# A change to a kernel

A Trainium2 kernel in Tile. Each change is traced through the code before it is run; then its result is given, and at the end why.

## The inputs

From the reference program:

~~~python
kernel_name = 'mk_seq_postln_d2_jaxref_r4_2a3e0e'
~~~

The reference program's inputs, by name, type and shape:

~~~text
L0_attn_x: float32 [8, 512, 256]
L0_attn_Wq: float32 [256, 256]
L0_attn_Wk: float32 [256, 256]
L0_attn_Wv: float32 [256, 256]
L0_attn_Wo: float32 [256, 256]
L0_ffn_w_red: float32 [256, 16]
L0_ffn_wg: float32 [8, 16]
L0_ffn_W1: float32 [8, 256, 512]
L0_ffn_b1: float32 [8, 512]
L0_ffn_W2: float32 [8, 512, 256]
L0_ffn_b2: float32 [8, 256]
L1_attn_qkv_w: float32 [256, 768]
L1_attn_qkv_b: float32 [768]
L1_attn_rq_w: float32 [256, 64]
L1_attn_rq_b: float32 [64]
L1_attn_rkv_w: float32 [256, 128]
L1_attn_rkv_b: float32 [128]
L1_attn_rout_w: float32 [64, 256]
L1_attn_rout_b: float32 [256]
L1_attn_out_w: float32 [256, 256]
L1_attn_out_b: float32 [256]
L1_attn_gl_w: float32 [16, 1]
L1_attn_gr_w: float32 [16, 1]
L1_ffn_ln_g: float32 [256]
L1_ffn_ln_b: float32 [256]
L1_ffn_bn_g: float32 [256]
L1_ffn_bn_b: float32 [256]
L1_ffn_bn_mean: float32 [256]
L1_ffn_bn_var: float32 [256]
L1_ffn_Wr: float32 [256, 8]
L1_ffn_br: float32 [8]
L1_ffn_W_down: float32 [8, 256, 64]
L1_ffn_b_down: float32 [8, 64]
L1_ffn_W_up: float32 [8, 64, 256]
L1_ffn_b_up: float32 [8, 256]
~~~

## The kernel

This version passes the check below. Parts that the changes do not touch are left out, as marked.

~~~python
from contextlib import ExitStack
import numpy as np
import concourse.bass as bass
import concourse.tile as tile
from concourse import mybir
from concourse.masks import make_identity
from concourse._compat import with_exitstack
F32 = mybir.dt.float32
BF16 = mybir.dt.bfloat16
I32 = mybir.dt.int32
AF = mybir.ActivationFunctionType
ALU = mybir.AluOpType
AX = mybir.AxisListType
PSUM = bass.MemoryType.PSUM
P = 128
S = 512
NT = S // P
D = 256
NC = D // P
HD = 16
E = 8
HID = 512
NHC = HID // P
B = 8
T = B * S
NSLOT = T // P + E - 1
NFULL = -(-((B - 1) * S - E * (P - 1)) // P)
NEARLY = E
LD = 64
NLAT = 64
LH = 4
FH = 64
EPS = 1e-5
BIG = 1.0e30
QSCALE = 0.25
SHIFT = 40.0
ORDERED = {
# ... lines 38 to 42 left out
SHAREB = 1.0
@with_exitstack
def postln_d2_kernel(ctx: ExitStack, tc: tile.TileContext, a, out):
    nc = tc.nc
    nb = a["x"].shape[0]
    assert nb == B
    const = ctx.enter_context(tc.tile_pool(name="const", bufs=1))
    wts = ctx.enter_context(tc.tile_pool(name="wts", bufs=1))
    tok = ctx.enter_context(tc.tile_pool(name="tok", bufs=4))
    feat = ctx.enter_context(tc.tile_pool(name="feat", bufs=4))
    tmp = ctx.enter_context(tc.tile_pool(name="tmp", bufs=4))
    ppool = ctx.enter_context(tc.tile_pool(name="ppool", bufs=4))
    qkp = ctx.enter_context(tc.tile_pool(name="qkp", bufs=3))
    evp = ctx.enter_context(tc.tile_pool(name="evp", bufs=2))
    junkp = ctx.enter_context(tc.tile_pool(name="junkp", bufs=1))
    rowp = ctx.enter_context(tc.tile_pool(name="rowp", bufs=4))
    hotp = ctx.enter_context(tc.tile_pool(name="hotp", bufs=1))
    dram = ctx.enter_context(tc.tile_pool(name="dram", bufs=2, space=bass.MemoryType.DRAM))
    small = ctx.enter_context(tc.tile_pool(name="small", bufs=2))
    ps_s = ctx.enter_context(tc.tile_pool(name="ps_s", bufs=3, space=PSUM))
    ps_w = ctx.enter_context(tc.tile_pool(name="ps_w", bufs=2, space=PSUM))
    ps_v = ctx.enter_context(tc.tile_pool(name="ps_v", bufs=1, space=PSUM))
    ps_f = ctx.enter_context(tc.tile_pool(name="ps_f", bufs=2, space=PSUM))
    def bank_s():
        return ps_s.tile([P, S], F32, tag="s", name="bank_s")
    def bank_w():
        return ps_w.tile([P, S], F32, tag="w", name="bank_w")
    def bank_v():
        return ps_v.tile([P, S], F32, tag="v", name="bank_v")
    def bank_f():
        return ps_f.tile([P, S], F32, tag="f", name="bank_f")
    def load(shape, src, name, eng=None, pool=wts):
        t = pool.tile(shape, F32, tag=name, name=name)
        (eng or nc.sync).dma_start(t, src)
        return t
    def rows(ap):
        return ap.rearrange("(c p) n -> p c n", p=P)
    def column(ap):
        return ap.rearrange("(c p) -> p c", p=P)
    def spread(ap, n):
        return ap.unsqueeze(0).to_broadcast([P, n])
    def tokens(ap):
        return ap.rearrange("(t p) d -> p t d", p=P)
    ident = const.tile([P, P], F32, tag="ident", name="ident")
    make_identity(nc, ident)
    def load_x(b):
        t = tok.tile([P, NT, D + 1], F32, tag="k", name="x_sb")
        nc.sync.dma_start(t[:, :, 0:D], tokens(a["x"][b]))
        return t
    x_next = load_x(0)
    wqkv0 = wts.tile([P, NC, 3 * D], F32, tag="wqkv", name="wqkv0")
    wq0, wk0, wv0 = (wqkv0[:, :, i * D : (i + 1) * D] for i in range(3))
    nc.sync.dma_start(wq0, rows(a["wqT"]))
    nc.scalar.dma_start(wk0, rows(a["wkT"]))
    rot = load([P, P], a["c_rot"], "rot")
    def lasting(name):
        return rowp.tile([P, 2 * (D + 1)], F32, tag="row", name=name)
    cos, sin, maskc = (lasting(name)[:, 0:S] for name in ("cos", "sin", "maskc"))
    nc.scalar.dma_start(cos, a["c_cos"])
    nc.sync.dma_start(sin, a["c_sin"])
    nc.scalar.dma_start(wv0, rows(a["wvT"]))
    pm = load([P, 4], a["c_pm"], "pm")
    nc.scalar.dma_start(maskc, a["c_maskc"])
    wo0 = load([P, NC, D], rows(a["woT"]), "wo")
    wred = load([P, NC, HD], rows(a["w_red"]), "wred", nc.scalar)
    wg = load([E, HD], a["wg"], "wg")
    iota8 = load([P, E], a["c_iota8"], "iota8", nc.scalar)
# ... lines 110 to 124 left out
    neghalf = const.tile([P, 1], F32, tag="neghalf", name="neghalf")
    nc.gpsimd.memset(neghalf, -0.5)
    vps = []
    for i in range(2):
        vp = const.tile([P, NT, D // HD, 2 * HD], F32, tag=f"vp{i}", name=f"vp{i}")
# ... lines 130 to 132 left out
    for g in range(2):
        mx = const.tile([P, NT, 4, 2 * HD], F32, tag=f"mx{g}", name=f"mx{g}")
# ... lines 135 to 137 left out
    zero = const.tile([32, 64], F32, tag="zero", name="zero")
    nc.gpsimd.memset(zero, 0.0)
    den_d, rec_d = [], []
    for i in range(2):
        den_d.append(dram.tile([2, 4, S], F32, tag=f"den{i}", name=f"den{i}", bufs=1))
        rec = dram.tile([2, 4, 2, S], F32, tag=f"rec{i}", name=f"rec{i}", bufs=1)
        for par in range(2):
            nc.sync.dma_start(
                rec[par, :, 1 - par, :].rearrange("s (h k) -> s h k", k=64), zero
            )
        rec_d.append(rec)
    ones = const.tile([P, P], F32, tag="ones", name="ones")
    nc.gpsimd.memset(ones, 1.0)
    base = const.tile([P, B * NT + 1, E], F32, tag="base", name="base")
    nc.gpsimd.memset(base[:, 0, :], 0.0)
    lists = const.tile([P, NC, P], F32, tag="lists", name="lists")
    nc.gpsimd.memset(lists, 0.0)
    iotab = const.tile([P, P], BF16, tag="iotab", name="iotab")
    places = tmp.tile([P, S], F32, tag="t", name="places")[:, 0:P]
    nc.scalar.dma_start(places, a["c_iotak"])
    nc.vector.tensor_copy(iotab, places)
    iotac = const.tile([P, NC * P], BF16, tag="iotac", name="iotac")
    for i in range(NC):
        nc.vector.tensor_scalar(
            iotac[:, i * P : (i + 1) * P], places, float(i * P - E), None, ALU.add
        )
    x1d = dram.tile([T, D + 1], F32, tag="x1d", name="x1d", bufs=1)
    x2d = dram.tile([T + NSLOT * P, D], F32, tag="x2d", name="x2d", bufs=1)
    def rsqrt_eps(dst, src, n):
        nc.gpsimd.tensor_scalar(dst, src, EPS, 1.0, ALU.add, ALU.mult)
        nc.gpsimd.tensor_tensor(dst, dst, neghalf.to_broadcast([P, n]), ALU.pow)
    waiting = []
    queue = []
    rest = {}
    units = [0]
    debt = [0.0]
    turn = [0]
    def later(units, fn):
        waiting.append([units, fn])
    def step(gen):
        try:
            cost = next(gen)
        except StopIteration:
            queue.remove(gen)
            return
        if isinstance(cost, tuple):
            cost, n = cost
            rest[gen] = units[0] + n
        debt[0] -= cost
    def other(share):
        for w in list(waiting):
            w[0] -= 1
            if w[0] <= 0:
                waiting.remove(w)
                w[1]()
        units[0] += 1
        debt[0] = min(debt[0] + share, 2.0 * share)
        while debt[0] > 0:
            awake = [gen for gen in queue if rest.get(gen, 0) <= units[0]]
            if not awake:
                break
            turn[0] ^= 1
            step(awake[turn[0] % min(2, len(awake))])
    def finish(gen, seq, what):
        while what not in seq:
            step(gen)
    def drain():
        while waiting or queue:
            while waiting:
                waiting.pop(0)[1]()
            if queue:
                step(queue[0])
        debt[0] = 0.0
    def to_features(src, dst):
        for c in range(NC):
            pt = bank_f()
            for t in range(NT):
                nc.tensor.transpose(
                    pt[:, t * P : (t + 1) * P], src[:, t, c * P : (c + 1) * P], ident
                )
            nc.scalar.copy(dst[:, c, :], pt)
            yield (0.8, 1) if c == NC - 1 else 0.8
    def project_T(dst_ps, w, col, xT, m=P):
        for kc in range(NC):
            nc.tensor.matmul(
                dst_ps, w[:, kc, col : col + m], xT[:, kc, :],
                start=(kc == 0), stop=(kc == NC - 1),
            )
    def statistics(x):
        mv = small.tile([P, NT, 2], F32, tag="mv", name="mv")
        for t in range(NT):
            st = small.tile([P, 6], F32, tag="st", name="st", bufs=4)
            nc.vector.bn_stats(st, x[:, t, :])
            nc.vector.bn_aggr(mv[:, t, :], st)
            if t == 1:
                yield 1.2
        return mv[:, :, 0], mv[:, :, 1]
    def apply(dst, src, rs, nm):
        for t in range(NT):
            nc.scalar.activation(
                dst[:, t, :], src[:, t, :], AF.Identity, bias=nm[:, t : t + 1],
                scale=rs[:, t : t + 1],
            )
            if t % 2 == 1:
                yield 1.2, 1
    def negated_mean(nm, mean, rs):
        nc.gpsimd.tensor_tensor(nm, mean, rs, ALU.mult)
        nc.gpsimd.tensor_scalar(nm, nm, -1.0, 1.0, ALU.mult, ALU.mult)
    def layernorm(dst, src, eps=None):
        mean, var = yield from statistics(src)
        rs = small.tile([P, NT], F32, tag="rs", name="rs")
        nm = small.tile([P, NT], F32, tag="nm", name="nm")
        if eps is None:
            rsqrt_eps(rs, var, NT)
        else:
            nc.gpsimd.tensor_tensor(rs, var, eps, ALU.add)
            nc.gpsimd.tensor_tensor(rs, rs, neghalf.to_broadcast([P, NT]), ALU.pow)
        negated_mean(nm, mean, rs)
        yield 1.2, 1
        yield from apply(dst, src, rs, nm)
    def layernorm_twice(dst, src, factor):
        mean, var = yield from statistics(src)
        rs = small.tile([P, NT], F32, tag="rs", name="rs")
        nm = small.tile([P, NT], F32, tag="nm", name="nm")
        rsqrt_eps(rs, var, NT)
        nc.gpsimd.tensor_tensor(nm, var, rs, ALU.mult)
        nc.gpsimd.tensor_tensor(nm, nm, rs, ALU.mult)
        rsqrt_eps(factor, nm, NT)
        nc.gpsimd.tensor_tensor(rs, factor, rs, ALU.mult)
        negated_mean(nm, mean, rs)
        yield 1.2, 2
        yield from apply(dst, src, rs, nm)
# ... lines 270 to 285 left out
    def scores(lay, top, low, u):
        products, banks = [], []
        for side, work in enumerate((top, low)):
            if work is None:
                continue
            seq, g, unit = work
            qk, par = seq["qk"][g // 2], g % 2
            pair = u if side == 0 else 1 - u
            mine = [bank_s() if side == 0 else bank_w() for _ in range(2)]
            banks.append(mine)
            at = 0
            for i, t in enumerate(unit):
                x0, nx = lay["keys" if side == 0 else "queries"][t]
                for j in range(2):
                    st = slice(64 * pair + 32 * j, 64 * pair + 32 * j + 32)
                    products.append((
                        i, mine[j][:, at : at + nx], qk[st, side, par, t * P : (t + 1) * P],
                        qk[st, 1 - side, par, x0 : x0 + nx],
                    ))
                at += nx
# ... lines 306 to 309 left out
        if top is not None:
# ... lines 311 to 314 left out
            for qt in unit:
                nk = lay["keys"][qt][1]
                for j in range(2):
                    junk = junkp.tile([P, S], BF16, tag="junk", name="junk")
# ... lines 319 to 329 left out
        pT = ppool.tile([P, 2, S], F32, tag="p", name="pT")
# ... lines 331 to 337 left out
    def take_max(seq, g):
        c, par = g // 2, g % 2
        mt = bank_f()
        for qt in range(NT):
            nc.tensor.transpose(
                mt[:, qt * P : (qt + 1) * P], mxs[par][:, qt].rearrange("p s r -> p (s r)"), ident
            )
        q = seq["qk"][c][:, 0, par, :]
        nc.vector.scalar_tensor_tensor(q, mt, -1.0, q, ALU.mult, ALU.add)
    def weighted(lay, seq, g, unit, pts, av):
        c, par = g // 2, g % 2
        at = 0
        for kt in unit:
            q0, nq = lay["queries"][kt]
            for s in range(4):
                nc.tensor.matmul(
                    av[32 * s : 32 * s + 32, q0 : q0 + nq],
                    seq["values"][:, kt, 8 * c + 2 * s + par, :], pts[s // 2][:, s % 2, at : at + nq],
                    start=(kt == 0), stop=(kt == lay["last"]), skip_group_check=True,
                )
            at += nq
    def normalise(lay, seq, c, ev):
        den, rec = den_d[c], rec_d[c]
        for par in range(2):
            nc.sync.dma_start(den[par], ev[16 * (1 - par) :: 32, par, :])
        dn = small.tile([64, 64], F32, tag="dn", name="dn")
        nc.sync.dma_start(dn, den.rearrange("p s (h k) -> (p s h) k", k=64))
        parts = []
        def reciprocals():
            rc = evp.tile([P, 2, S], F32, tag="rc", name="rc", bufs=1)
            parts.append(rc)
            nc.vector.tensor_scalar(dn, dn, 1e-30, lay["double"], ALU.max, ALU.mult)
            nc.vector.reciprocal(dn, dn)
            for par in range(2):
                nc.sync.dma_start(
                    rec[par, :, par, :].rearrange("s (h k) -> s h k", k=64),
                    dn[32 * par : 32 * par + 32, :],
                )
                nc.sync.dma_start(
                    rc[:, par, :],
                    rec[par].rearrange("s z q -> (s z) q").unsqueeze(1).to_broadcast([8, 16, S]),
                )
            later(4, product)
        def product():
            rc = parts[0]
            nc.gpsimd.tensor_tensor(ev[:, 0, :], ev[:, 0, :], rc[:, 0, :], ALU.mult)
            nc.vector.tensor_tensor(ev[:, 1, :], ev[:, 1, :], rc[:, 1, :], ALU.mult)
            later(1, total)
        def total():
            o = seq["oT"][:, c, :]
            if lay["bias"] is None:
                nc.vector.tensor_tensor(o, ev[:, 0, :], ev[:, 1, :], ALU.add)
            else:
                nc.vector.scalar_tensor_tensor(
                    o, ev[:, 0, :], lay["bias"][:, c : c + 1], ev[:, 1, :], ALU.add, ALU.add
                )
                nc.vector.memset(o[:, 0:1], 0.0)
            seq["done"] += 1
        later(5, reciprocals)
    def attention(lay, seqs, prepare, conclude, share):
        groups = [(b, g) for b in range(nb) for g in range(4)]
        def begin(b):
            seqs[b] = {"done": 0, "group": 0}
            gen = prepare(b, seqs[b])
            queue.append(gen)
            return gen
        nu = len(lay["k_units"])
        steps = [(n, k) for n in range(len(groups)) for k in range(nu)]
        ready, ending = {}, {}
        def start():
            ready[0] = begin(0)
        def end(b):
            ending[b] = conclude(b, seqs[b])
            queue.append(ending[b])
        def maxima(i):
            if i >= len(steps):
                return None
            n, k = steps[i]
            b, g = groups[n]
            finish(ready[b], seqs[b], "scores")
            return seqs[b], g, lay["q_units"][k]
        late = []
        def products():
            seq, g, unit, pts, av = late.pop()
            weighted(lay, seq, g, unit, pts, av)
            if unit is not lay["k_units"][-1]:
                return
            if g % 2 == 0:
                seq["ev"] = evp.tile([P, 2, S], F32, tag="ev", name="ev")
            nc.scalar.copy(seq["ev"][:, g % 2, :], av)
            if g % 2 == 1:
                normalise(lay, seq, g // 2, seq["ev"])
        def first():
            for i in range(nu + 1):
                for u in range(2):
                    scores(lay, maxima(i), None, u)
                    yield
            take_max(seqs[0], 0)
        def follow():
            for i, (n, k) in enumerate(steps):
                advance(i, n, k)
            products()
            if lay["third"]:
                drain()
            end(nb - 1)
        def advance(i, n, k):
            b, g = groups[n]
            seq = seqs[b]
            if k == 0 and g == 0:
                if b + 1 < nb:
                    ready[b + 1] = begin(b + 1)
                if b > 0:
                    end(b - 1)
                seq["oT"] = feat.tile([P, NC, S], F32, tag="f", name="oT")
            seq["group"] = g
            unit = lay["k_units"][k]
            low = (seq, g, unit)
# ... lines 455 to 457 left out
            if late:
                products()
            if k == nu - 1 and n + 1 < len(groups):
                take_max(seqs[groups[n + 1][0]], groups[n + 1][1])
            pts[0] = scores(lay, maxima(i + nu + 1), low, 1)
# ... lines 463 to 483 left out
    def first_argmax(dl, oh, n):
        eq = small.tile([P, n, E], F32, tag="eq", name="eq")
        nc.vector.tensor_scalar(eq, dl, 0.0, None, ALU.is_equal)
        io = iota8.unsqueeze(1).to_broadcast([P, n, E])
        nc.vector.tensor_tensor(eq, eq, io, ALU.mult)
        mn = small.tile([P, n], F32, tag="mn", name="mn")
        nc.vector.tensor_reduce(mn, eq, AX.X, ALU.min)
        if oh is not None:
            nc.vector.tensor_tensor(oh, io, mn.unsqueeze(2).to_broadcast([P, n, E]), ALU.is_equal)
        return mn
    def indirect(out, out_index, in_, in_index):
        return nc.gpsimd.indirect_dma_start(
            out=out, in_=in_,
            out_offset=out_index if out_index is None else bass.IndirectOffsetOnAxis(ap=out_index, axis=0),
            in_offset=in_index if in_index is None else bass.IndirectOffsetOnAxis(ap=in_index, axis=0),
        )
    seqs0, seqs1 = {}, {}
    lay0 = {
        "last": 2, "third": False, "first": 0.6, "double": 1.0, "bias": None,
        "mask": lambda nk: maskc[:, S - nk :],
        "keys": [(0, (qt + 1) * P) for qt in range(NT)],
        "queries": [(kt * P, S - kt * P) for kt in range(NT)],
        "q_units": [(3,), (2, 0), (1,)], "k_units": [(0,), (1, 3), (2,)],
        "select": lambda unit, pT: [
            (pT[:, :, at : at + P], [[0, 2], [1, P]], 0, -1)
            for at in ((0, S - P) if len(unit) > 1 else (0,))
        ],
    }
    def layer0_prepare(b, seq):
        nonlocal x_next
        seq["rows"] = x_next
        x = seq["x"] = x_next[:, :, 0:D]
        if b + 1 < nb:
            x_next = load_x(b + 1)
        xT = feat.tile([P, NC, S], F32, tag="f", name="xT")
        yield from to_features(x, xT)
        seq["qk"] = []
        for c in range(NC):
            while c > 0 and b > 0 and seqs0[b - 1]["group"] < 2:
                yield 0.0, 1
            qk = qkp.tile([P, 2, 2, S], F32, tag="qk", name="qk")
            seq["qk"].append(qk)
            for j, (w, scale) in enumerate(((wq0, QSCALE), (wk0, 1.0))):
                ps = bank_f()
                project_T(ps, w, c * P, xT)
                raw = tmp.tile([P, S], F32, tag="t", name="raw")
                nc.scalar.activation(raw, ps, AF.Copy, scale=scale)
                rc = tmp.tile([P, S], F32, tag="t", name="rcos")
                nc.gpsimd.tensor_tensor(rc, raw, cos, ALU.mult)
                yield 1.8, 1
                rp = bank_f()
                nc.tensor.matmul(rp, rot, raw, start=True, stop=True)
                rs = tmp.tile([P, S], F32, tag="t", name="rsin")
                nc.vector.tensor_tensor(rs, rp, sin, ALU.mult)
                yield 0.9
                nc.vector.tensor_tensor(rs, rs, rc, ALU.add)
                for par in range(2):
                    if j == 0:
                        nc.gpsimd.tensor_scalar(
                            qk[:, j, par, :], rs, pm[:, par : par + 1], 1.0, ALU.mult, ALU.mult
                        )
                    else:
                        nc.gpsimd.tensor_scalar(
                            qk[:, j, par, :], rs, pm[:, par : par + 1], pm[:, 2 + par : 3 + par],
                            ALU.mult, ALU.add,
                        )
                yield 0.7
        seq["scores"] = True
        yield from values(vps[b % 2], wv0, 0, xT)
        seq["values"] = vps[b % 2]
    wgT = const.tile([HD, E], F32, tag="wgT", name="wgT")
    def router_rows():
        wgsq = small.tile([E, HD], F32, tag="wgsq", name="wgsq")
        nc.vector.tensor_tensor(wgsq, wg, wg, ALU.mult)
        wgn = small.tile([E, 1], F32, tag="wgn", name="wgn")
        nc.vector.tensor_reduce(wgn, wgsq, AX.X, ALU.add)
        half = small.tile([E, 1], F32, tag="half", name="half")
        nc.gpsimd.memset(half, 0.5)
        nc.gpsimd.tensor_tensor(wgn, wgn, half, ALU.pow)
        nc.vector.tensor_scalar(wgn, wgn, 1e-4, None, ALU.max)
        nc.vector.reciprocal(wgn, wgn)
        nc.vector.tensor_scalar(wgsq, wg, wgn, None, ALU.mult)
        wgps = bank_f()
        nc.tensor.transpose(wgps[0:HD, 0:E], wgsq, ident[0:E, 0:E])
        nc.vector.tensor_copy(wgT, wgps[0:HD, 0:E])
    def load_experts(b):
        for e in range(2 * b, min(2 * b + 2, E)):
            nc.sync.dma_start(w1[:, e], rows(a["W1"][e]))
            nc.sync.dma_start(w2[:, :, e, :], rows(a["W2"][e]))
    def layer0_conclude(b, seq):
        x1 = seq["x"]
        if b == 0:
            router_rows()
        while seq["done"] < NC:
            yield 0.0, 1
        yield from project_residual(seq["oT"], wo0, x1)
        yield from layernorm(x1, x1)
        load_experts(b)
        xT = feat.tile([P, NC, S], F32, tag="f", name="x1T")
        yield from to_features(x1, xT)
        xr = bank_f()
        project_T(xr[0:HD, :], wred, 0, xT, HD)
        xr_sb = tmp.tile([P, S], F32, tag="t", name="xr_sb")
        nc.scalar.copy(xr_sb[0:HD, :], xr[0:HD, :])
        yield 1.8, 1
        lg = bank_f()
        for t in range(NT):
            nc.tensor.matmul(
                lg[:, t * E : (t + 1) * E], xr_sb[0:HD, t * P : (t + 1) * P], wgT,
                start=True, stop=True,
            )
        lgv = lg[:, 0 : NT * E].rearrange("p (t e) -> p t e", e=E)
        mx = small.tile([P, NT], F32, tag="lmx", name="lmx")
        nc.vector.tensor_reduce(mx, lgv, AX.X, ALU.max)
        dl = small.tile([P, NT, E], F32, tag="dl", name="dl", bufs=1)
        nc.vector.tensor_tensor(dl, lgv, mx.unsqueeze(2).to_broadcast([P, NT, E]), ALU.subtract)
        ex = small.tile([P, NT, E], F32, tag="ex", name="ex", bufs=1)
        nc.scalar.activation(ex, dl, AF.Exp)
        oh = small.tile([P, NT, E], F32, tag="oh", name="oh")
        expert_of = first_argmax(dl, oh, NT)
        yield 1.2, 1
        den = small.tile([P, NT], F32, tag="rden", name="rden")
        nc.vector.tensor_reduce(den, ex, AX.X, ALU.add)
        nc.vector.reciprocal(seq["rows"][:, :, D], den)
        nc.sync.dma_start(tokens(x1d[b * S : (b + 1) * S, :]), seq["rows"])
        ohf = oh.rearrange("p t e -> p (t e)")
        rk = bank_f()
# ... lines 611 to 620 left out
        rank = small.tile([P, NT, E], F32, tag="rank", name="rank", bufs=1)
# ... lines 622 to 626 left out
        place = small.tile([P, NT], F32, tag="place", name="place")
        nc.vector.tensor_reduce(place, rank, AX.X, ALU.add)
        yield 1.3, 1
        ki = small.tile([P, NT], I32, tag="ki", name="ki")
        nc.vector.tensor_copy(ki, place)
        nc.vector.tensor_scalar(ki, ki, P - 1, None, ALU.bitwise_and)
        col = small.tile([P, NT], F32, tag="col", name="col")
        nc.vector.tensor_copy(col, ki)
        cell = small.tile([P, NT], F32, tag="cell", name="cell")
        nc.vector.tensor_tensor(cell, place, col, ALU.subtract)
        nc.vector.scalar_tensor_tensor(cell, cell, E / P, expert_of, ALU.mult, ALU.add)
        n = NC if (b + 1) * NT * E > P else 1
        for tt in range(NT // 2):
            hot = hotp.tile([P, 2, 4 * P], BF16, tag="hot", name="hot")
# ... lines 641 to 653 left out
            for c in range(n):
                for i in range(2):
                    for k in range(2):
                        nc.tensor.matmul(
                            lt[:, c * P : (c + 1) * P], hot[:, i, (2 + c) * P : (3 + c) * P],
                            hot[:, i, k * P : (k + 1) * P], start=(i == 0 and k == 0),
                            stop=(i == 1 and k == 1), skip_group_check=True,
                        )
            lv = lists.rearrange("p c k -> p (c k)")[:, 0 : n * P]
            nc.vector.tensor_tensor(lv, lt[:, 0 : n * P], lv, ALU.add)
            yield 0.8
        if b + 1 >= nb - 1:
            yield from layer0_listing(b + 1 - (nb - 1))
    listed = {}
    early = const.tile([P, NC], F32, tag="early", name="early")
    chosen = const.tile([P, NC], F32, tag="chosen", name="chosen")
    def layer0_listing(stage):
        first = stage * NFULL
        n = NSLOT - NFULL if stage else NFULL
        def of_cells(ap, name):
            both = small.tile([P, E], F32, tag="both", name="both")
            nc.vector.tensor_tensor(both, ce, ap, ALU.mult)
            one = small.tile([P, 1], F32, tag=name, name=name)
            nc.vector.tensor_reduce(one, both, AX.X, ALU.add)
            return one
        count = of_cells(base[:, B * NT if stage else (B - 1) * NT, :], "count")
        can = small.tile([P, NC], F32, tag="can", name="can")
        nc.vector.tensor_scalar(can, bounds[:, 1 - stage, :], count, None, ALU.is_lt)
        if stage == 0:
            before = of_cells(base[:, B // 2 * NT, :], "before")
            nc.vector.tensor_scalar(early, bounds[:, 0, :], before, None, ALU.is_lt)
        else:
            nc.vector.tensor_tensor(can, can, chosen, ALU.subtract)
        m = small.tile([P, 2, 2, NC], F32, tag="m", name="m")
# ... lines 688 to 700 left out
        sl = small.tile([P, 2, NC], F32, tag="sl", name="sl")
# ... lines 702 to 704 left out
        slot = small.tile([P, NC], F32, tag="slot", name="slot")
# ... lines 706 to 708 left out
        sel = small.tile([P, NC, n], F32, tag="sel", name="sel", bufs=1)
# ... lines 710 to 714 left out
        at = bank_f()
        for i, m in ((0, P), (1, 1)):
            for c in range(NC):
                nc.tensor.matmul(
                    at[0:m, i * P : i * P + n], ecell if i else lists[:, c, :], sel[:, c, :],
                    start=(c == 0), stop=(c == NC - 1), skip_group_check=True,
                )
        gi = const.tile([P, n], I32, tag=f"gi{stage}", name=f"gi{stage}")
        nc.vector.tensor_scalar(gi, at[:, 0:n], -1.0, 0.0, ALU.add, ALU.max)
        no = small.tile([P, n], F32, tag="no", name="no")
# ... lines 725 to 727 left out
        si = const.tile([P, n], I32, tag=f"si{stage}", name=f"si{stage}")
        nc.vector.scalar_tensor_tensor(si, at[:, 0:n], -1.0, no, ALU.add, ALU.add)
        ei = const.tile([1, n], I32, tag=f"ei{stage}", name=f"ei{stage}")
# ... lines 731 to 733 left out
    def layer0_slots(w1, w2, beside):
        b2b = qkp.tile([P, 2, 2, S], F32, tag="qk", name="b2b").rearrange("p a b (u d) -> p (a b u) d", d=D)
        nc.sync.dma_start(b2b, a["b2"].unsqueeze(0).to_broadcast([P, E, D]))
        pairs, rows_of, xts, hgs, pss, es, mvs = {}, {}, {}, {}, {}, {}, {}
        def list_of(j):
            stage = int(j >= NFULL)
            if stage not in listed:
                finish(ending0[nb - 2 + stage], listed, stage)
            return [t[:, j - stage * NFULL : j - stage * NFULL + 1] for t in listed[stage]]
        def fetch(j):
            gi = list_of(j)[0]
            if j % 2 == 0:
                pairs[j // 2] = lasting("rows")
            rows_of[j] = pairs[j // 2][:, j % 2 * (D + 1) : (j % 2 + 1) * (D + 1)]
            indirect(rows_of[j], None, x1d[0 : (B - 1) * S, :] if j < NFULL else x1d, gi)
        def expert(j):
            es[j] = nc.values_load(
                list_of(j)[2][0:1, :],
                engines=[mybir.EngineType.PE, mybir.EngineType.DVE, mybir.EngineType.Activation],
                min_val=0, max_val=E - 1,
            )
        def gathered(j):
            pt = bank_v()
            for c in range(NC):
                nc.tensor.transpose(
                    pt[:, c * P : (c + 1) * P], rows_of[j][:, c * P : (c + 1) * P], ident
                )
            xts[j] = tmp.tile([P, S], F32, tag="t", name="xt")
            nc.scalar.copy(xts[j][:, 0:D], pt[:, 0:D])
        def hidden(j):
            ps = pss[j] = [bank_s(), bank_w()]
            for kc in range(NC):
                nc.tensor.matmul(
                    ps[0], xts[j][:, kc * P : (kc + 1) * P],
                    w1[:, bass.ds(es[j], 1), kc, :].rearrange("p e h -> p (e h)"),
                    start=(kc == 0), stop=(kc == NC - 1),
                )
            hgs[j] = ppool.tile([P, 2, S], F32, tag="p", name="hg")
            nc.vector.tensor_copy(hgs[j][:, 0, :], ps[0])
        def activated(j):
            h, g, ps = hgs[j][:, 0, :], hgs[j][:, 1, :], pss[j]
            for hc in range(NHC):
                nc.tensor.transpose(ps[1][:, hc * P : (hc + 1) * P], h[:, hc * P : (hc + 1) * P], ident)
            for hc in range(NHC):
                nc.scalar.activation(
                    g[:, hc * P : (hc + 1) * P], ps[1][:, hc * P : (hc + 1) * P], AF.Gelu,
                    bias=b1c[:, hc, bass.ds(es[j], 1)],
                )
        def outputs(j):
            y, g, x = hgs[j][:, 0, 0:D], hgs[j][:, 1, :], rows_of[j]
            yp = bank_f()
            for hc in range(NHC):
                nc.tensor.matmul(
                    yp[:, 0:D], g[:, hc * P : (hc + 1) * P],
                    w2[:, hc, bass.ds(es[j], 1), :].rearrange("p e d -> p (e d)"),
                    start=(hc == 0), stop=(hc == NHC - 1),
                )
# ... lines 791 to 796 left out
            st = small.tile([P, 6], F32, tag="st", name="st", bufs=4)
            nc.vector.bn_stats(st, x[:, 0:D])
            mv = mvs[j] = small.tile([P, 2], F32, tag="jmv", name="jmv", bufs=3)
            nc.vector.bn_aggr(mv, st)
            rsqrt_eps(mv[:, 1:2], mv[:, 1:2], 1)
        def stored(j):
            x, mv = rows_of[j][:, 0:D], mvs[j]
            nc.vector.tensor_scalar(x, x, mv[:, 0:1], mv[:, 1:2], ALU.subtract, ALU.mult)
            ins = indirect(x2d, list_of(j)[1], x, None).ins
            tc.declare_no_dep(ins, group="x2d", reason="no two places of slots have the same row")
            tc.add_to_no_dep_group("x2d", ins)
        for j in range(3):
# ... lines 809 to 828 left out
    def window(unit, pT):
        v = pT.rearrange("p j (a w k) -> p j a w k", w=2, k=P)
        n = sum(kt < NT - 1 for kt in unit)
        return [
            (v[:, :, :, 0, :], [[0, 2], [0, 2], [1, P]], -1, -1),
            (v[:, :, 0:n, 1, :], [[0, 2], [0, n], [-P, P]], -1, P + 1),
        ]
    lay1 = {
        "last": NT - 1, "third": True, "first": 1.0, "double": 2.0, "bias": None, "mask": lambda nk: maskw if nk > P else maskw0,
        "keys": [(0, P)] + [((qt - 1) * P, 2 * P) for qt in range(1, NT)],
        "queries": [(kt * P, 2 * P) for kt in range(NT - 1)] + [((NT - 1) * P, P)],
# ... lines 840 to 842 left out
    def latent(xT, seq):
        pool = rem1.tile([P, NC, 2, NLAT], F32, tag="pool", name="pool", bufs=1)
# ... lines 845 to 850 left out
        rq = tmp.tile([P, S], F32, tag="t", name="rq")
# ... lines 852 to 865 left out
        rk = rem1.tile([LD, NLAT], F32, tag="rk", name="rk", bufs=1)
        nc.scalar.activation(rk, ps[0:LD, 0:NLAT], AF.Identity, bias=rkb, scale=NLAT / S)
        rv = rem1.tile([P, LD], F32, tag="rv", name="rv", bufs=1)
        nc.vector.scalar_tensor_tensor(rv, ps[:, P : P + LD], NLAT / S, rvb, ALU.mult, ALU.add)
        kbd = rem1.tile([LD, LH, NLAT], F32, tag="kbd", name="kbd", bufs=1)
# ... lines 871 to 874 left out
        rvbd = rem1.tile([P, 2, LD], F32, tag="rvbd", name="rvbd", bufs=1)
# ... lines 876 to 880 left out
        for tt in range(NT // 2):
# ... lines 882 to 888 left out
            pl = tmp.tile([P, S], F32, tag="t", name="pl")
# ... lines 890 to 897 left out
            mx = small.tile([P, 2 * LH], F32, tag="mx", name="lat_mx", bufs=2)
# ... lines 899 to 905 left out
            den = small.tile([P, 2 * LH], F32, tag="den", name="lat_den", bufs=2)
# ... lines 907 to 912 left out
            )
            yield (1.1, 2) if tt == 1 else 1.1
        plT = rem1.tile([P, 2, S], F32, tag="plT", name="plT", bufs=1)
        for i in range(2):
# ... lines 917 to 922 left out
            nc.scalar.copy(plT[:, i, :], tp)
            yield (0.8, 1) if i == 1 else 0.8
        ps = bank_f()
        for i in range(2):
# ... lines 927 to 929 left out
        lat = tmp.tile([P, S], F32, tag="t", name="lat")
        nc.scalar.copy(lat[0:LD, :], ps[0:LD, :])
        yield 1.8, 1
        rem = rem1.tile([P, NC, S], F32, tag="rem", name="rem")
        for c in range(NC):
            ps = bank_f()
            nc.tensor.matmul(
                ps, routw[:, c * P : (c + 1) * P], lat[0:LD, :], start=True, stop=True
            )
            nc.scalar.activation(
                rem[:, c, :], ps, AF.Identity, bias=routb[:, c : c + 1], scale=0.5
            )
            yield 0.9
        seq["rem"] = rem
    fetched = {}
    def layer1_fetch(b):
        fetched[b] = (tok if b < 2 else tok1).tile(
            [P, NT, D], F32, tag="k" if b < 2 else "k1", name="x2"
        )
        nc.sync.dma_start(fetched[b], tokens(x2d[b * S : (b + 1) * S, :]))
    def layer1_prepare(b, seq):
        if b == 0:
            layer1_fetch(0)
            layer1_fetch(1)
            yield 0.0, 1
        seq["x"] = x2 = fetched.pop(b)
        xT = feat.tile([P, NC, S], F32, tag="f", name="x2T")
        yield from to_features(x2, xT)
        seq["qk"] = []
        for c in range(NC):
            while c > 0 and b > 0 and seqs1[b - 1]["group"] < 2:
                yield 0.0, 1
            qk = qkp.tile([P, 2, 2, S], F32, tag="qk", name="qk")
            seq["qk"].append(qk)
            for j, scale in enumerate((qsc, pm)):
                ps = bank_f()
                project_T(ps, wqkv, j * D + c * P, xT)
                for par in range(2):
                    nc.scalar.activation(
                        qk[:, j, par, :], ps, AF.Identity,
                        bias=qkb[:, j, c, par : par + 1], scale=scale[:, par : par + 1],
                    )
                yield 1.8
        seq["scores"] = True
        yield from values(vps[b % 2], wqkv, 2 * D, xT)
        seq["values"] = vps[b % 2]
        if 0 < b < nb - 1:
            layer1_fetch(b + 1)
        while not opened:
            yield 0.0, 1
        nc.gpsimd.tensor_tensor(x2, x2, ob.unsqueeze(1).to_broadcast([P, NT, D]), ALU.add)
        yield from latent(xT, seq)
    def layer1_conclude(b, seq):
        oT, x3 = seq["oT"], seq["x"]
        while seq["done"] < NC or "rem" not in seq:
            yield 0.0, 1
        rem = seq["rem"]
        for c in range(NC):
            z = bank_f()
            nc.tensor.matmul(z, gl, oT[:, c, :], start=True, stop=False)
            nc.tensor.matmul(z, gr, rem[:, c, :], start=False, stop=True)
            g = tmp.tile([P, S], F32, tag="t", name="g")
            nc.scalar.activation(g, z, AF.Tanh)
            d = tmp.tile([P, S], F32, tag="t", name="d")
            nc.gpsimd.tensor_tensor(d, oT[:, c, :], rem[:, c, :], ALU.subtract)
            nc.gpsimd.tensor_tensor(rem[:, c, :], oT[:, c, :], rem[:, c, :], ALU.add)
            yield 1.8, 1
            nc.vector.tensor_tensor(g, g, d, ALU.mult)
            nc.vector.tensor_tensor(oT[:, c, :], rem[:, c, :], g, ALU.add)
            yield (1.4, 2) if c == NC - 1 else 1.4
        yield from project_residual(oT, wo1, x3)
        zn = tok.tile([P, NT, D], F32, tag="k", name="zn")
        factor = small.tile([P, NT], F32, tag="factor", name="factor", bufs=3)
        yield from layernorm_twice(zn, x3, factor)
        zT = zt1.tile([P, NC, S], F32, tag="z", name="zT")
        zs = small.tile([P, NC], F32, tag="zs", name="zs")
        for c in range(NC):
# ... lines 1007 to 1014 left out
            )
            yield (0.8, 1) if c == NC - 1 else 0.8
        nc.vector.tensor_tensor(zs, zs, bna, ALU.mult)
        nc.vector.tensor_tensor(zs, zs, bnc, ALU.add)
        zb = tmp.tile([P, S], F32, tag="t", name="zb")
# ... lines 1020 to 1030 left out
        l1 = small.tile([P, E], F32, tag="l1", name="l1")
        nc.vector.tensor_tensor(l1, lg[:, 0:E], br, ALU.add)
        yield 0.4
        mx = small.tile([P, 1], F32, tag="l1mx", name="l1mx")
# ... lines 1035 to 1037 left out
        ii = small.tile([P, 4], I32, tag="ii", name="ii")
        nc.vector.scalar_tensor_tensor(ii, rstep, ie, rfirst, ALU.mult, ALU.add)
        wd = rem1.tile([P, NC, FH], F32, tag="wd", name="wd", bufs=1)
        for kc in range(NC):
            indirect(wd[:, kc, :], None, wdown, ii[:, kc : kc + 1])
        bd = rem1.tile([FH, 1], F32, tag="bd", name="bd", bufs=1)
        indirect(bd, None, bdown, ii[0:FH, 2:3])
        wu = rem1.tile([FH + 2, D], F32, tag="wu", name="wu", bufs=1)
        indirect(wu[0:FH, :], None, wup, ii[0:FH, 2:3])
        indirect(wu[FH : FH + 2, :], None, bup, ii[0:2, 3:4])
        ex = small.tile([P, E], F32, tag="l1ex", name="l1ex")
        gate = small.tile([P, 1], F32, tag="gate", name="gate")
        nc.scalar.activation(ex, l1, AF.Exp, accum_out=gate)
        nc.vector.reciprocal(gate, gate)
        yield 1.0
        later(4, lambda: queue.append(layer1_expert(b, factor, zn, zT, wd, bd, wu, gate)))
    def layer1_expert(b, factor, y, zT, wd, bd, wu, gate):
        gates = small.tile([P, 2, NT], F32, tag="gates", name="gates")
# ... lines 1056 to 1059 left out
        hT = tmp.tile([P, S], F32, tag="t", name="hT")
# ... lines 1061 to 1078 left out
        yield from layernorm(y, y, gates[:, 1])
        nc.sync.dma_start(tokens(out[b]), y)
        yield 0.1
    start0, first0, follow0, ending0 = attention(
        lay0, seqs0, layer0_prepare, layer0_conclude, SHARE0
    )
    start1, first1, follow1, _ = attention(lay1, seqs1, layer1_prepare, layer1_conclude, SHARE1)
    begun, opened = [], []
    qsc = const.tile([P, 2], F32, tag="qsc", name="qsc")
    qkb = const.tile([P, 2, NC, 2], F32, tag="qkb", name="qkb")
    def layer1_scales():
        nc.vector.tensor_scalar(qsc, pm[:, 0:2], QSCALE, None, ALU.mult)
        for c in range(NC):
            nc.vector.tensor_scalar(qkb[:, 0, c, :], qsc, bqk[:, c : c + 1], None, ALU.mult)
            nc.vector.scalar_tensor_tensor(
                qkb[:, 1, c, :], pm[:, 0:2], bqk[:, NC + c : NC + c + 1], pm[:, 2:4],
                ALU.mult, ALU.add,
            )
    def layer1_begin():
        if not begun:
            layer1_scales()
            start1()
            begun.append(first1())
        elif "scores" in seqs1[0]:
            next(begun[0], None)
    with tc.tile_pool(name="experts", bufs=1) as experts:
        w1 = experts.tile([P, E, NC, HID], F32, tag="w1", name="w1")
        w2 = experts.tile([P, NHC, E, D], F32, tag="w2", name="w2")
        with tc.manual_schedule(engines=ORDERED):
            start0()
            for _ in first0():
                pass
            follow0()
            wqkv = load([P, NC, 3 * D], rows(a["qkv_w"]), "wqkv")
            bqk = load([P, 2 * NC], column(a["qkv_b"][0 : 2 * D]), "bqk")
            layer0_slots(w1, w2, layer1_begin)
    w1p = ctx.enter_context(tc.tile_pool(name="w1p", bufs=1))
    tok1 = ctx.enter_context(tc.tile_pool(name="tok1", bufs=5))
    zt1 = ctx.enter_context(tc.tile_pool(name="zt1", bufs=2))
    rem1 = ctx.enter_context(tc.tile_pool(name="rem1", bufs=3))
    wo1 = load([P, NC, D], rows(a["out_w"]), "wo")
    def load1(shape, src, name):
        return load(shape, src, name, pool=w1p)
    bv = load1([P, NC], column(a["qkv_b"][2 * D : 3 * D]), "bv")
    rowm = load1([P, 2], a["c_rowm"], "rowm")
    rqw = load1([P, NC, LD], rows(a["rq_w"]), "rqw")
    rqb = load1([LD, 1], a["rq_b"].unsqueeze(1), "rqb")
    rkvw = load1([P, NC, 2 * LD], rows(a["rkv_w"]), "rkvw")
    rkb = load1([LD, 1], a["rkv_b"][0:LD].unsqueeze(1), "rkb")
    rvb = load1([P, LD], spread(a["rkv_b"][LD : 2 * LD], LD), "rvb")
    maskl = load1([P, NT, NLAT], a["c_maskl"], "maskl")
    latblk = load1([LD, LH], a["c_latblk"], "latblk")
    rvblk = load1([P, 2, LD], a["c_rvblk"], "rvblk")
    routw = load1([LD, D], a["rout_w"], "routw")
    routb = load1([P, NC], column(a["rout_b"]), "routb")
    hblk = load1([P, P], a["c_hblk"], "hblk")
    ob = load1([P, D], spread(a["out_b"], D), "ob")
    glr = w1p.tile([P, 2], F32, tag="glr", name="glr")
    for h in range(P // HD):
        nc.sync.dma_start(glr[h * HD : (h + 1) * HD, 0:1], a["gl_w"])
        nc.sync.dma_start(glr[h * HD : (h + 1) * HD, 1:2], a["gr_w"])
    lng = load1([P, NC], column(a["ln_g"]), "lng")
    lnb = load1([P, NC], column(a["ln_b"]), "lnb")
# ... lines 1142 to 1144 left out
    bnv = load1([P, NC], column(a["bn_var"]), "bnv")
    wr = load1([P, NC, E], rows(a["Wr"]), "wr")
    br = load1([P, E], spread(a["br"], E), "br")
    gl = w1p.tile([P, P], F32, tag="gl", name="gl")
    gr = w1p.tile([P, P], F32, tag="gr", name="gr")
    bna = w1p.tile([P, NC], F32, tag="bna", name="bna")
    bnc = w1p.tile([P, NC], F32, tag="bnc", name="bnc")
    rstep = w1p.tile([P, 4], F32, tag="rstep", name="rstep")
    rfirst = w1p.tile([P, 4], F32, tag="rfirst", name="rfirst")
    lay1["bias"] = bv
    def layer1_constants():
# ... lines 1156 to 1165 left out
        for i, (n, off) in enumerate(((D, 0), (D, P), (FH, 0), (1, None))):
            nc.gpsimd.memset(rstep[:, i : i + 1], float(n))
            if off is None:
                nc.gpsimd.memset(rfirst[:, i : i + 1], float(E * n))
            else:
                nc.vector.tensor_scalar(rfirst[:, i : i + 1], iotap, float(E * n + off), None, ALU.add)
        opened.append(True)
    with tc.manual_schedule(engines=ORDERED):
        for _ in begun[0]:
            pass
        later(3, layer1_constants)
        follow1()
        drain()
def _constants():
# ... lines 1180 to 1182 left out
    ang = np.tile(np.repeat(ang, 2, axis=1), (1, P // HD)).T
# ... lines 1184 to 1226 left out
_NAMES = {
    "x": "L0_attn_x", "w_red": "L0_ffn_w_red", "wg": "L0_ffn_wg", "W1": "L0_ffn_W1",
    "W2": "L0_ffn_W2", "b2": "L0_ffn_b2",
    "qkv_w": "L1_attn_qkv_w", "qkv_b": "L1_attn_qkv_b", "rq_w": "L1_attn_rq_w",
    "rq_b": "L1_attn_rq_b", "rkv_w": "L1_attn_rkv_w", "rkv_b": "L1_attn_rkv_b",
# ... lines 1232 to 1238 left out
_TRANSPOSED = {
    "wqT": "L0_attn_Wq", "wkT": "L0_attn_Wk", "wvT": "L0_attn_Wv", "woT": "L0_attn_Wo",
}
def kernel(**inputs):
# ... lines 1243 to 1252 left out
    for k, v in arrays.items():
        feed[f"in_{k}"] = v
        aps[k] = nc.dram_tensor(f"in_{k}", v.shape, mybir.dt.from_np(v.dtype), kind="ExternalInput").ap()
    out = nc.dram_tensor("out_0", arrays["x"].shape, F32, kind="ExternalOutput").ap()
# ... lines 1257 to 1261 left out
~~~

## The check

Each version is built for the chip and then run in the instruction-level simulator with its race detector on. The run must end, and the outputs must be finite and agree with the reference within bounds. A version can fail by a data race, a semaphore race, a deadlock, NaN or inf, wrong values, a read of memory that it has not written, or a refusal by the build. The simulator fills memory that was never written with NaN and refuses most reads of bytes that still belong to an earlier tile. Tile gives a tile its slot at its first write; tiles of one tag take their slots in the order in which the code first writes them, while other ready work may be reordered; a deadlock over slots is found when the kernel is built.

## Change 1, to the kernel above

~~~diff
--- before.py
+++ after.py
@@ -171,7 +171,7 @@
     rest = {}
     units = [0]
     debt = [0.0]
-    turn = [0]
+    turn, turns = [0], [2]
     def later(units, fn):
         waiting.append([units, fn])
     def step(gen):
@@ -196,8 +196,8 @@
             awake = [gen for gen in queue if rest.get(gen, 0) <= units[0]]
             if not awake:
                 break
-            turn[0] ^= 1
-            step(awake[turn[0] % min(2, len(awake))])
+            turn[0] += 1
+            step(awake[len(awake) > 1 and turn[0] % turns[0] == 0])
     def finish(gen, seq, what):
         while what not in seq:
             step(gen)
@@ -239,7 +239,7 @@
                 scale=rs[:, t : t + 1],
             )
             if t % 2 == 1:
-                yield 1.2, 1
+                yield (1.2, 1) if t == NT - 1 else 1.2
     def negated_mean(nm, mean, rs):
         nc.gpsimd.tensor_tensor(nm, mean, rs, ALU.mult)
         nc.gpsimd.tensor_scalar(nm, nm, -1.0, 1.0, ALU.mult, ALU.mult)
@@ -377,7 +377,7 @@
                     rc[:, par, :],
                     rec[par].rearrange("s z q -> (s z) q").unsqueeze(1).to_broadcast([8, 16, S]),
                 )
-            later(4, product)
+            later(3, product)
         def product():
             rc = parts[0]
             nc.gpsimd.tensor_tensor(ev[:, 0, :], ev[:, 0, :], rc[:, 0, :], ALU.mult)
@@ -393,7 +393,7 @@
                 )
                 nc.vector.memset(o[:, 0:1], 0.0)
             seq["done"] += 1
-        later(5, reciprocals)
+        later(4, reciprocals)
     def attention(lay, seqs, prepare, conclude, share):
         groups = [(b, g) for b in range(nb) for g in range(4)]
         def begin(b):
@@ -519,9 +519,10 @@
         yield from to_features(x, xT)
         seq["qk"] = []
         for c in range(NC):
-            while c > 0 and b > 0 and seqs0[b - 1]["group"] < 2:
-                yield 0.0, 1
-            qk = qkp.tile([P, 2, 2, S], F32, tag="qk", name="qk")
+            if c == 1 and b % 2 == 0:
+                qk = w2[:, :, E - 2 : E, :].rearrange("p (a u) e d -> p a u (e d)", a=2)
+            else:
+                qk = qkp.tile([P, 2, 2, S], F32, tag="qk", name="qk")
             seq["qk"].append(qk)
             for j, (w, scale) in enumerate(((wq0, QSCALE), (wk0, 1.0))):
                 ps = bank_f()
@@ -569,7 +570,11 @@
     def load_experts(b):
         for e in range(2 * b, min(2 * b + 2, E)):
             nc.sync.dma_start(w1[:, e], rows(a["W1"][e]))
-            nc.sync.dma_start(w2[:, :, e, :], rows(a["W2"][e]))
+            if e < E - 2:
+                nc.sync.dma_start(w2[:, :, e, :], rows(a["W2"][e]))
+        if b == nb - 2:
+            for e in range(E - 2, E):
+                nc.sync.dma_start(w2[:, :, e, :], rows(a["W2"][e]))
     def layer0_conclude(b, seq):
         x1 = seq["x"]
         if b == 0:
@@ -957,9 +962,10 @@
         yield from to_features(x2, xT)
         seq["qk"] = []
         for c in range(NC):
-            while c > 0 and b > 0 and seqs1[b - 1]["group"] < 2:
-                yield 0.0, 1
-            qk = qkp.tile([P, 2, 2, S], F32, tag="qk", name="qk")
+            if c == 1 and b % 2 == 1:
+                qk = rem1.tile([P, 2, 2, S], F32, tag="qk1", name="qk1", bufs=1)
+            else:
+                qk = qkp.tile([P, 2, 2, S], F32, tag="qk", name="qk")
             seq["qk"].append(qk)
             for j, scale in enumerate((qsc, pm)):
                 ps = bank_f()
@@ -975,7 +981,7 @@
         seq["values"] = vps[b % 2]
         if 0 < b < nb - 1:
             layer1_fetch(b + 1)
-        while not opened:
+        while not opened or b > 0 and "rem" not in seqs1[b - 1]:
             yield 0.0, 1
         nc.gpsimd.tensor_tensor(x2, x2, ob.unsqueeze(1).to_broadcast([P, NT, D]), ALU.add)
         yield from latent(xT, seq)
@@ -1108,7 +1114,9 @@
             start0()
             for _ in first0():
                 pass
+            turns[0] = 3
             follow0()
+            turns[0] = 2
             wqkv = load([P, NC, 3 * D], rows(a["qkv_w"]), "wqkv")
             bqk = load([P, 2 * NC], column(a["qkv_b"][0 : 2 * D]), "bqk")
             layer0_slots(w1, w2, layer1_begin)
~~~

### Trace

1. Hunks in diff order.
 - `turns = [2]` and the new `step(awake[...])`: which of the first two awake generators is stepped.
 - `apply`: a rest only after the last pair of tiles.
 - `later(3, product)`, `later(4, reciprocals)`: delays before touching `dn`, `rc`, `ev`.
 - `layer0_prepare`: the wait on `group` is gone. For c = 1 and even b, `qk` is a view of `w2[:, :, 6:8, :]`.
 - `load_experts`: W2 of experts 6 and 7 is loaded at b = 6.
 - `layer1_prepare`: for c = 1 and odd b, `qk` is a new `rem1` tile, tag `qk1`, bufs 1. The group wait is gone.
 - The gate before `latent` also asks for `rem` of b-1.
 - `turns[0]` is 3 around `follow0()`, then 2.

2. Selector. `len(awake) > 1 and turn[0] % turns[0] == 0` is a bool, so the index is 0 or 1, and index 1 occurs only with two awake entries. An idle generator yields `0.0, 1`, which sets `rest[gen]` to `units[0] + 1`, so the `while debt[0] > 0` loop cannot spin on it. Closed.

3. The view. `w2` is [P, 4, 8, 256]; the slice is [P, 4, 2, 256]. With a = 2, u = 2, the group (e d) has strides 256 and 1 with d = 256, so it merges to 512 contiguous elements. The shape is [P, 2, 2, 512], that of a `qkp` tile. Dim 0 remains the partition, as the Trainium skill's SBUF page requires of an engine operand. The writers `qk[:, j, par, :]` run over j = 0, 1 and par = 0, 1, so all 2048 elements are written before `seq["scores"]` is set. `w2` is bound before `start0()` steps anything. Legal and fully written.

4. Does an expert load land on a live `qk`? For b = 0..2 the loop gives e = 0..5, and `w2[:, :, e, :]` is disjoint from columns of e = 6, 7. At b = 3 only `w1` gets e = 6, 7. At b = 6 the inner range is range(12, 8), empty, and then W2[6] and W2[7] are loaded. That call sits in `layer0_conclude(6)`, queued by `end(b - 1)` at step (b = 7, g = 0, k = 0). The last `low = (seq, g, unit)` of batch 6 belongs to the step before. Batch 7 is odd, so its c = 1 goes to `qkp`. No write to the view follows the load, and Tile orders the load after the recorded reads. Closed.

5. Are experts 6 and 7 loaded before `layer0_slots` reads them? `hidden` and `outputs` need `list_of(j)`; for j = 0 it calls `finish(ending0[6], listed, 0)`. `load_experts(6)` precedes `yield from layer0_listing(0)` inside that generator. All w2 experts are written first.

6. View reuse across even batches. `prepare(2)` is queued at step (1, 0, 0); every score product of batch 0 is emitted at steps of batch 0. Batch 2 overwrites only dead data. Batches 4 and 6 are the same.

7. `qkp` slots in layer 0, three of them. b = 0 takes one, b = 1 takes two. b = 2 takes the slot of b = 0, dead since batch 1 began; b = 3 takes the two of b = 1, dead since batch 2 began. At most 1 + 2 are live. The removed wait protected a fourth tile that no longer exists. `b2b` then takes the slot of b = 6 after `follow0()`.

8. Layer 1. b = 0 takes two `qkp` tiles while `b2b` holds the third: three. b = 1 starts in `follow1()`, after the slots work, and takes `b2b`'s slot for c = 0 and `qk1` for c = 1. b = 2 takes the two of b = 0. `qk1` is next written at b = 3, queued when batch 2 starts, after the last score of batch 1. Is `rem1` bound by then? `start1()` runs earlier, inside `layer0_slots`, but only for b = 0, whose test `b % 2 == 1` is false. Closed.

9. Space. The late pools replace `experts`, which is 32768 + 32768 = 65536 B. `tok1`: 5 x 4096 = 20480. `zt1`: 2 x 4096 = 8192. `rem1`: rem 12288, pool 1024, rk 256, rv 256, kbd 1024, rvbd 512, plT 4096, wd 512, bd 32, wu 1024, sum 21024; with `qk1` 8192 it is 29216. `w1p`: the large tiles rqw 512, rkvw 1024, rvb 256, maskl 1024, rvblk 512, routw 1024, hblk 512, ob 1024, gl 512, gr 512 make 6912, and the small ones at 32 B granularity about 650. Total near 65450 B, just under the 65536 that fitted. The three lines left out in the `w1p` loads look like normalisation columns, but this is not visible. Space appears to hold, narrowly; other padding would also eat whatever slack lies above the earlier peak.

10. Could the new gate hang? `prepare(b)` waits for `rem` of b-1, set at the end of `latent` in `prepare(b-1)`, which was queued earlier. `drain` steps `queue[0]`, and the older prepare is always in front. `opened` comes from `waiting`, emptied first. `finish(..., "scores")` stops before the gate because `seq["scores"]` is set earlier. No cycle. The gate also keeps two `latent` bodies from interleaving over the bufs = 1 tags of `rem1`.

11. `vps[b % 2]`. Without the group wait, `values` of b + 1 may be emitted earlier, and it overwrites the buffer of b - 1. The last `products()` of b - 1 is emitted within the first step of batch b. `prepare(b + 1)` must first spend 1.6 + 4 x 3.4 = 15.2 units of cost in layer 0, or 1.6 + 4 x 1.8 = 8.8 in layer 1. `debt` is capped at twice the share, so that takes many units unless the share were huge. The ORDERED and share lines are left out; nothing printed points to such a value.

12. Shared tags. In `feat`, live tiles are oT(b-1), oT(b), xT(b+1) and x1T(b-1), the last taken after oT(b-1) is used: four at most. In layer 1, x2T(b+1) lives until `latent`; with oT(b-1) and oT(b) that is three, and four if x2T(b) lingers. In `tok`, x(b+1) is loaded when prepare(b) starts and needs the slot that is free after conclude(b-3)'s last use of x(b-3); conclude(b-3) has had a whole batch by then. With `turns` 3 it gets a third of the steps only beside a live prepare, which now runs unblocked and ends sooner. `done` also arrives after 4 + 3 + 1 = 8 units rather than 10. The exact pace rests on left-out costs, so a slot deadlock is possible but not shown.

13. Delays and rest. `rc` has one slot; its chain is now shorter, so it is free before the next `normalise`. A callback added during `other` is not in `list(waiting)`, so the counts stay exact. The `apply` change alters emission positions only; Tile supplies the semaphores.

14. Weighing. No fault is certain. The riskiest new access is the `qk` view over `w2`, closed by `if b == nb - 2` inside a generator queued after the last scores of batch 6. Residual risks are the narrow space sum and a slot deadlock in `tok` or `tmp` from the new pace. The forecast is a pass.

Verdict before the run: it passes the check (chance of passing: 82 in 100).

### Result

The version passed the check.

## Why change 1 passed

A near version deadlocked:

~~~text
DeadlockException: Deadlock detected!
Tile x2_13057 (needed by I-13058, InstDMACopy from kernel.py::954) is waiting for a slot of tag 'k1' of pool 'tok1' (bufs=5); all of that tag's slots are held by x2_10651, x2_11425, x2_12241, x2_9152, x2_9827.
Tile kbd_9212 (needed by I-9213, InstTensorTensor from kernel.py::876) is waiting for a slot of tag 'kbd' (without tag= or offset=, a tile's tag is its name) of pool 'rem1' (bufs=1); all of that tag's slots are held by kbd_9110.
If the tiles on a line above must be live at the same time, raise bufs= for their tag or give some of them another tag.
  line 1265, in kernel: with tile.TileContext(nc) as tc:
~~~

From that version to this one:

~~~diff
--- before.py
+++ after.py
@@ -982,5 +982,5 @@
         if 0 < b < nb - 1:
             layer1_fetch(b + 1)
-        while not opened:
+        while not opened or b > 0 and "rem" not in seqs1[b - 1]:
             yield 0.0, 1
         nc.gpsimd.tensor_tensor(x2, x2, ob.unsqueeze(1).to_broadcast([P, NT, D]), ALU.add)
~~~

The easiest break is `latent`. Its tiles `kbd`, `rvbd` and `plT` have `bufs=1`, and it yields between their uses. The change drops the `group` wait that slowed `layer1_prepare`, so prepare(b) can reach `latent` while prepare(b-1) is still inside it. The line that keeps it right is `while not opened or b > 0 and "rem" not in seqs1[b - 1]:`. `rem` is set on the last line of `latent`, so two bodies never overlap in emission.

The near version has only `while not opened:`. In its message `kbd_9212` waits for the one slot held by `kbd_9110`. `x2_9152` lies between them in number. The first `tok1` tile is batch 2's, fetched by prepare(1) just before the gate, so the two `kbd` tiles are likely batches 0 and 1. The older tile's remaining uses then stand later in the ordered emission than the younger's first write, which gives the cycle. `x2_13057`, likely batch 7, waiting behind five `tok1` tiles is likely a consequence. The rule, from the message and the check's text: a slot is granted at first write and freed only after the earlier tile's last use.

The view over `w2` is safe because `if b == nb - 2:` loads experts 6 and 7 only after batch 6's last scores.

The trace in hindsight. The forecast was right. Step 10 decided it: the gate "keeps two `latent` bodies from interleaving over the bufs = 1 tags", the fault the near version shows. Step 6 is false in "every score product of batch 0 is emitted at steps of batch 0": `first()` emits the top-side products of nu + 1 = 4 units before any step. They come earlier still, so its conclusion holds. The sums recount correctly: 15.2 and 8.8, 21024 and 29216, 6912, about 65450 against 65536, and 8 units rather than 10. Steps 9, 11 and 12 rested on left-out lines, costs or shares. The pass settles the space doubt, the `vps` pace and the slot deadlock for this build; it says nothing of the chip.

To carry over. When a wait that paced interleaved generators is removed, list every `bufs=1` tag that each body holds across a yield, and find the condition that keeps the next batch's body out until the earlier one has emitted its last use.
